# A change to a kernel

A Trainium2 kernel in raw Bass. Each change is traced through the code before it is run; then its result is given, and at the end why.

## The inputs

From the reference program:

~~~python
kernel_name = 'mk_recurrent_d1_jaxref_r8_216fce'
_drawn_inputs = setup_inputs
def setup_inputs(seed: int=0):
    np.random.seed(seed)
    _w = jnp.asarray
    def _L0_attn_setup():
        import jax, jax.numpy as jnp
        import numpy as np
        B, T, C, H = (2, 256, 256, 16)
        HD = C // H
        BASE = 10000.0
        def _rope_tables(seq_len, d):
            p = jnp.arange(d // 2, dtype=jnp.float32)
            theta = jnp.power(BASE, -2.0 ** p / d)
            pos = jnp.arange(1, seq_len + 1, dtype=jnp.float32)[:, None]
            c = pos * theta
            ang = jnp.concatenate([c, c], axis=-1)
            return (jnp.cos(ang), jnp.sin(ang))
        def _rope(x):
            d = x.shape[-1]
            cos, sin = _rope_tables(x.shape[-2], d)
            half = d // 2
            x_rot = jnp.concatenate([-x[..., half:], x[..., :half]], axis=-1)
            return x * cos + x_rot * sin
        key = jax.random.key(seed)
        k1, k2, k3 = jax.random.split(key, 3)
        x = jax.random.normal(k1, (B, T, C), dtype=jnp.float32)
        Wqkv = jax.random.normal(k2, (3 * C, C), dtype=jnp.float32) * 0.02
        bqkv = jnp.zeros((3 * C,), dtype=jnp.float32)
        Wo = jax.random.normal(k3, (C, C), dtype=jnp.float32) * 0.02
        bo = jnp.zeros((C,), dtype=jnp.float32)
        return {'x': x, 'Wqkv': Wqkv, 'bqkv': bqkv, 'Wo': Wo, 'bo': bo}
    _L0_attn_in = _L0_attn_setup()
    def _L0_ffn_setup():
        import math
        import jax, jax.numpy as jnp
        import numpy as np
        DIM = 256
        RANK = 8
        B, T = (4, 512)
        def _orthogonal(key, n):
            a = jax.random.normal(key, (n, n), dtype=jnp.float32)
            q, r = jnp.linalg.qr(a)
            q = q * jnp.sign(jnp.diagonal(r))[None, :]
            return q
        key = jax.random.key(seed)
        kx, kf = jax.random.split(key)
        x = jax.random.normal(kx, (B, T, DIM), dtype=jnp.float32)
        fkeys = jax.random.split(kf, RANK)
        factors = jnp.stack([_orthogonal(fkeys[r], DIM) * (r + 1) ** (-0.5) for r in range(RANK)])
        bias = jnp.zeros((DIM,), dtype=jnp.float32)
        return {'x': x, 'factors': factors, 'bias': bias}
    _L0_ffn_in = _L0_ffn_setup()
    _d = {'L0_attn_x': _L0_attn_in['x'], 'L0_attn_Wqkv': _L0_attn_in['Wqkv'], 'L0_attn_bqkv': _L0_attn_in['bqkv'], 'L0_attn_Wo': _L0_attn_in['Wo'], 'L0_attn_bo': _L0_attn_in['bo'], 'L0_ffn_factors': _L0_ffn_in['factors'], 'L0_ffn_bias': _L0_ffn_in['bias']}
    _x0 = _d['L0_attn_x']
    _d['L0_attn_x'] = jax.random.normal(jax.random.fold_in(jax.random.key(seed), 1), (4, 512, 256), dtype=_x0.dtype)
    del _x0
    return _d
def setup_inputs(seed=0):
    import zlib
    import numpy as np
    out = dict(_drawn_inputs(seed))
    spreads = {'L0_attn_bqkv': (0.0, 0.754), 'L0_attn_bo': (0.0, 0.397), 'L0_ffn_bias': (0.0, 0.8)}
    factors = {'L0_attn_Wqkv': 8.0, 'L0_attn_Wo': 4.974}
    for name, (base, spread) in spreads.items():
        noise = np.random.default_rng([zlib.crc32(name.encode()), seed]).standard_normal(out[name].shape)
        drawn = base * np.exp(spread * noise) if base else spread * noise
        out[name] = jnp.asarray(drawn.astype(out[name].dtype))
    for name, factor in factors.items():
        out[name] = (out[name] * factor).astype(out[name].dtype)
    return out
~~~

## The kernel

This version passes the check below.

~~~python
from contextlib import ExitStack
import numpy as np
import concourse.bass as bass
from concourse import mybir
ALU = mybir.AluOpType
ACT = mybir.ActivationFunctionType
AX_X = mybir.AxisListType.X
F32 = mybir.dt.float32
F32R = mybir.dt.float32r
BF16 = mybir.dt.bfloat16
P = 128
B, T, C = 4, 512, 256
H, HD = 16, 16
HALF = HD // 2
RANK = 8
QT = T // P
KC = C // P
Q_PARTS = (0, 0, 1, 1, 0, 2)
K_PARTS = (0, 1, 0, 1, 2, 0)
DOT_ROWS = len(Q_PARTS) * HD
SHIFT_ROWS = 2
ROWS = DOT_ROWS + SHIFT_ROWS
GROUPS = H // 4
PAIRS = H // 2
UNITS = 2
UH = H // UNITS
UR = P // UNITS
UP = PAIRS // UNITS
UG = GROUPS // UNITS
PARITIES = 2
STACKED_PARTS = (Q_PARTS, K_PARTS)
STACK_DMAS = 2 * 5
EPS = 1e-5
MASKED = -1e30
TWO_ONES = float(np.array([0x3F803F80], np.uint32).view(np.float32)[0])
SPLIT_PRODUCTS = ((0, 0), (0, 1), (1, 0))
SCORE_BANKS = 3
EXP_BANKS = 2
WORK_BANKS = 2
X_SLOTS = 3
PROB_SLOTS = 3
MAX_CHUNKS = 11
LEAD = 0.5
EXP_CHUNKS = 5
def max_chunk(group, c):
    h = 4 * group
    if c < 4:
        return 3, [h + c]
    if c < 8:
        return 2, [h + c - 4]
    if c < 10:
        return 1, [h + 2 * (c - 8), h + 2 * (c - 8) + 1]
    return 0, [h, h + 1, h + 2, h + 3]
def exp_chunk(pair, c):
    h = 2 * pair
    if c < 2:
        return [(h + c, 0, 0)]
    if c < 4:
        return [(h + c - 2, 1, 0), (h + c - 2, 3, 3 * P)]
    return [(h, 2, 0), (h + 1, 2, 2 * P)]
def prob_place(head, key_tile):
    for c in range(EXP_CHUNKS):
        for h, j, col in exp_chunk(head // 2, c):
            if (h, j) == (head, key_tile):
                return c, col
def timed(steps, start, end):
    return [(start + (end - start) * n / len(steps), step) for n, step in enumerate(steps)]
def attention_steps(b, u):
    s = []
    for pair in range(u * UP, (u + 1) * UP):
        before = (b * PAIRS + pair) // 2 - 1
        gb, g = before // GROUPS, before % GROUPS
        for c in range(EXP_CHUNKS):
            s.append(("scores", b, pair * EXP_CHUNKS + c))
            if pair % 2 == 0 and before >= 0:
                s += {1: [("values", gb, g)], 3: [("take_o", gb, g)]}.get(c, [])
            if pair % 2 == 1 and before >= 0 and c == 0:
                s.append(("turn_o", gb, g))
    return s
def plan():
    steps = []
    for b in range(B):
        at = float(UNITS * b)
        start, span = {0: (-3.2, 0.3), 1: (-1.3, 0.9), 3: (at - 2.8, 0.8)}.get(b, (at - 3.0, 0.8))
        for share, kind, i in (
                (-0.5, "stats", 0), (-0.4, "rstd", 0), (-0.1, "normalise", 0), (0.0, "turn_x", 0), (0.05, "turn_x", 1),
                (0.15, "project_qk", 0), (0.25, "project_qk", 1), (0.3, "rotate", 0), (0.45, "high", 0),
                (0.46, "project_qk", 2), (0.48, "project_qk", 3), (0.5, "rest", 0), (0.65, "middle", 0),
                (0.68, "rotate", 1), (0.7, "low", 0), (0.9, "high", 1), (0.95, "rest", 1),
                (1.1, "middle", 1), (1.15, "low", 1)):
            steps.append((start + span * share, (kind, b, i)))
        steps.append((start - 0.8 * span if b >= X_SLOTS else -9.0, ("load", b, 0)))
        steps += [(start + 1.2 * span, ("stack", b, u)) for u in range(UNITS)]
        start, span = (at - 1.35, 0.45) if b else (-2.0, 0.15)
        steps += timed([("project_vg", b, t) for t in range(QT)] + [("gate_tanh", b, 0), ("gate", b, 0)],
                       start, start + span)
        for u in range(UNITS):
            unit = at + u
            n = UG * MAX_CHUNKS
            steps += timed([("maxima", b, i) for i in range(u * n, (u + 1) * n)], unit - 1.0 - LEAD, unit - LEAD)
            steps.append((unit - LEAD + 0.02, ("shift", b, u)))
            steps += timed(attention_steps(b, u), unit, unit + 1)
        start = at + UNITS + 0.4
        steps += timed([("turn_y", b, 0), ("turn_y", b, 1), ("project_o", b, 0), ("project_o", b, 1)],
                       start, start + 0.2)
    end = UNITS * B
    g = GROUPS - 1
    steps += timed([("values", B - 1, g), ("take_o", B - 1, g), ("turn_o", B - 1, g)], end, end + 0.1)
    return [step for _, step in sorted(steps, key=lambda s: s[0])]
WORK_KINDS = ("turn_x", "project_qk", "project_vg", "shift", "turn_o", "turn_y", "project_o")
def block_kernel(nc, x, wqk, bqk, wv, wo, factors, bias_rows, cos, sin, out):
    steps = plan()
    seen, nth, work_order = {}, {}, []
    for step in steps:
        seen[step[0]] = seen.get(step[0], 0) + 1
        nth[step] = seen[step[0]]
        if step[0] in WORK_KINDS:
            work_order.append(step)
    work_use = {step: n for n, step in enumerate(work_order)}
    def count(kind, b, i=0):
        return nth[(kind, b, i)]
    with ExitStack() as ctx:
        def sb(name, shape, dt=F32):
            return ctx.enter_context(nc.sbuf_tensor(name, shape, dt))
        def bank(name):
            return ctx.enter_context(nc.psum_tensor(name, [P, 512], F32))
        def sem(name):
            return ctx.enter_context(nc.semaphore(name))
        ident = sb("ident", [P, P])
        ident_bf = sb("ident_bf", [P, P], BF16)
        later_k = sb("later_k", [P, P], BF16)
        later_q = sb("later_q", [P, P], BF16)
        cos_t = sb("cos_t", [P, T])
        sin_t = sb("sin_t", [P, T])
        wqk_sb = sb("wqk_sb", [P, 2, KC, 4 * P], F32R)
        bqk_sb = sb("bqk_sb", [P, 4])
        wvg_sb = sb("wvg_sb", [P, 2, KC, 2 * C], F32R)
        wo_sb = sb("wo_sb", [P, 2, KC, C], F32R)
        bias_sb = sb("bias_sb", [P, 3 * C])
        xbuf = sb("xbuf", [P, X_SLOTS, QT, C])
        stats = sb("stats", [P, QT, 6])
        moments = sb("moments", [P, QT, 2])
        rstd = sb("rstd", [P, QT])
        minus_half = sb("minus_half", [P, QT])
        xn = sb("xn", [P, QT, C])
        gate_t = xn
        xnT = sb("xnT", [P, 2, KC, T], F32R)
        rotated = [sb(f"rotated_{n}", [P, 2, T]) for n in "qk"]
        by_sin = sb("by_sin", [P, 2, T])
        parts = sb("parts", [P, 2, 3, 2, T], BF16)
        qk = [[sb(f"stack_{n}{i}", [P, H, T], BF16) for n in "qk"] for i in range(2)]
        vaug = sb("vaug", [P, 2, QT, H, HD + 1])
        gate = sb("gate", [P, 2, QT, C])
        rowmax = sb("rowmax", [P, QT, H])
        shift = sb("shift", [UH, SHIFT_ROWS, T], BF16)
        probs = sb("probs", [P, PROB_SLOTS, EXP_CHUNKS, T])
        oT = sb("oT", [P, T])
        rden = sb("rden", [P, QT, 4])
        y = sb("y", [P, QT, C])
        yT = sb("yT", [P, 2, KC, T], F32R)
        result = sb("result", [P, 2, 2, C])
        stage = probs[:, :, :, :].rearrange("p a c t -> p (a c t)")
        fac_end = KC * RANK * C
        fac = stage[:, 0:fac_end].rearrange("p (k r e) -> p k r e", k=KC, r=RANK)
        raw_qk = stage[:, fac_end:fac_end + KC * 4 * P].rearrange("p (k n) -> p k n", k=KC)
        raw_v, raw_o = (stage[:, a:a + KC * C].rearrange("p (k n) -> p k n", k=KC)
                        for a in (fac_end + KC * 4 * P, fac_end + KC * (4 * P + C)))
        score_ps = [bank(f"score_ps{i}") for i in range(SCORE_BANKS)]
        exp_ps = [bank(f"exp_ps{i}") for i in range(EXP_BANKS)]
        o_ps = bank("o_ps")
        work_ps = [bank(f"work_ps{i}") for i in range(WORK_BANKS)]
        s_weights = sem("weights_loaded")
        s_vweights = sem("vg_weights_loaded")
        s_x = [sem(f"x_loaded{i}") for i in range(X_SLOTS)]
        s_consts = sem("constants_built")
        s_pool_own = sem("pool_own")
        s_dve_own = sem("dve_own")
        s_ones = sem("value_ones_set")
        s_k_ones = sem("stack_ones_set")
        s_fac = sem("factors_loaded")
        s_bias = sem("bias_loaded")
        s_factors = sem("factors_summed")
        s_split_high = sem("weights_high")
        s_split = sem("weights_split")
        s_high_x = sem("xnT_high_ready")
        s_high_y = sem("yT_high_ready")
        done_pe = {k: sem(f"pe_{k}") for k in WORK_KINDS + ("maxima", "scores", "values")}
        taken = {k: sem(f"taken_{k}") for k in WORK_KINDS + ("maxima", "scores", "take_o")}
        s_moments = sem("moments_ready")
        s_rstd = sem("rstd_ready")
        s_xn = sem("xn_ready")
        s_rotated = sem("rotated_ready")
        s_high = sem("high_ready")
        s_rest = sem("rest_ready")
        s_middle = sem("middle_ready")
        s_low = sem("low_ready")
        s_placed = [sem("high_placed"), sem("middle_placed")]
        s_stack = [[sem(f"stacked{i}_{u}") for u in range(UNITS)] for i in range(PARITIES)]
        s_shift = [[sem(f"shift_stacked{i}_{u}") for u in range(UNITS)] for i in range(PARITIES)]
        s_gate_t = sem("gate_tanh_ready")
        s_gate = sem("gate_ready")
        s_gated = sem("output_gated")
        s_result = sem("result_ready")
        s_out = [sem(f"out_stored{i}") for i in range(2)]
        x_v = x.rearrange("b (t p) c -> b p t c", p=P)
        out_v = out.rearrange("b (t p) c -> b p t c", p=P)
        def work(step):
            return work_ps[work_use[step] % WORK_BANKS]
        def wait_work_bank(pe, step):
            n = work_use[step] - WORK_BANKS
            if n >= 0:
                before = work_order[n]
                pe.wait_ge(taken[before[0]], nth[before])
        block = ctx.enter_context(nc.Block())
        @block.sync
        def _(sp):
            sp.dma_start(xbuf[:, 0], x_v[0]).then_inc(s_x[0], 16)
            sp.dma_start(raw_qk, wqk.rearrange("(k p) n -> p k n", p=P)).then_inc(s_weights, 16)
            sp.dma_start(bqk_sb[:], bqk).then_inc(s_weights, 16)
            sp.dma_start(cos_t[:], cos).then_inc(s_weights, 16)
            sp.dma_start(sin_t[:], sin).then_inc(s_weights, 16)
            sp.dma_start(raw_v, wv.rearrange("(k p) n -> p k n", p=P)).then_inc(s_vweights, 16)
            sp.dma_start(raw_o, wo.rearrange("(k p) n -> p k n", p=P)).then_inc(s_vweights, 16)
            for k in range(KC):
                sp.dma_start(fac[:, k], factors[:, k * P:(k + 1) * P, :].rearrange("r p e -> p r e")
                             ).then_inc(s_fac, 16)
            sp.dma_start(bias_sb[:], bias_rows).then_inc(s_bias, 16)
            for kind, b, i in steps:
                if kind == "load" and b > 0:
                    if b >= X_SLOTS:
                        sp.wait_ge(s_result, count("project_o", b - X_SLOTS, 1))
                    sp.dma_start(xbuf[:, b % X_SLOTS], x_v[b]).then_inc(s_x[b % X_SLOTS], 16)
                elif kind == "stack":
                    if b >= PARITIES:
                        sp.wait_ge(done_pe["scores"], count("scores", b - PARITIES, (i + 1) * UP * EXP_CHUNKS - 1))
                    kept = (("high", s_high), ("middle", s_middle), ("low", s_low))
                    stacked = s_stack[b % PARITIES][i]
                    def place(n, part):
                        name, signal = kept[part]
                        sp.wait_ge(signal, count(name, b, n))
                        row = STACKED_PARTS[n].index(part) * HD
                        for half in range(2):
                            sp.dma_start(qk[b % PARITIES][n][row + half * HALF:row + (half + 1) * HALF,
                                                             i * UH:(i + 1) * UH, :],
                                         parts[i * UR:(i + 1) * UR, n, part, half, :]
                                         ).then_inc(stacked if part == 2 else s_placed[part], 16)
                    def repeat(n, part):
                        sp.wait_ge(s_placed[part], 2 * 16 * (2 * (UNITS * b + i) + n + 1))
                        stack = qk[b % PARITIES][n][:, i * UH:(i + 1) * UH, :]
                        first, *others = (g * HD for g, held in enumerate(STACKED_PARTS[n]) if held == part)
                        for row in others:
                            sp.dma_start(stack[row:row + HD], stack[first:first + HD]).then_inc(stacked, 16)
                    place(0, 0)
                    repeat(0, 0)
                    place(0, 1)
                    place(0, 2)
                    place(1, 0)
                    repeat(0, 1)
                    place(1, 1)
                    repeat(1, 0)
                    place(1, 2)
                    repeat(1, 1)
                elif kind == "project_o":
                    n = count(kind, b, i)
                    sp.wait_ge(s_result, n)
                    sp.dma_start(out_v[b, :, 2 * i:2 * i + 2, :], result[:, i]).then_inc(s_out[i], 16)
            for i in range(2):
                sp.wait_ge(s_out[i], 16 * B)
        products = [(k, parts_of) for k in range(KC) for parts_of in SPLIT_PRODUCTS]
        @block.tensor
        def _(pe):
            for step in steps:
                kind, b, i = step
                if kind in WORK_KINDS:
                    wait_work_bank(pe, step)
                    ps = work(step)
                if kind == "turn_x":
                    if b == 0 and i == 0:
                        pe.wait_ge(s_consts, 4)
                    pe.wait_ge(s_xn, count("normalise", b))
                    for t in range(QT):
                        mm = pe.transpose(ps[:, t * P:(t + 1) * P], xn[:, t, i * P:(i + 1) * P], ident[:])
                    mm.then_inc(done_pe[kind], 1)
                elif kind == "project_qk":
                    if b == 0 and i == 0:
                        pe.wait_ge(s_split, 1)
                    pe.wait_ge(taken["turn_x"], count("turn_x", b, KC - 1))
                    for n, (k, (a, m)) in enumerate(products):
                        mm = pe.matmul(ps[:, :], wqk_sb[:, a, k, i * P:(i + 1) * P], xnT[:, m, k, :],
                                       start=(n == 0), stop=(n == len(products) - 1))
                    mm.then_inc(done_pe[kind], 1)
                elif kind == "project_vg":
                    if b == 0 and i == 0:
                        pe.wait_ge(s_split, 4)
                    for n, (k, (a, m)) in enumerate(products):
                        mm = pe.matmul(ps[:, :], xnT[:, a, k, i * P:(i + 1) * P], wvg_sb[:, m, k, :],
                                       start=(n == 0), stop=(n == len(products) - 1))
                    mm.then_inc(done_pe[kind], 1)
                elif kind == "maxima":
                    n = count(kind, b, i)
                    if n > SCORE_BANKS:
                        pe.wait_ge(taken[kind], n - SCORE_BANKS)
                    if i % (UG * MAX_CHUNKS) == 0:
                        unit = i // (UG * MAX_CHUNKS)
                        pe.wait_ge(s_stack[b % PARITIES][unit], 16 * STACK_DMAS * (b // PARITIES + 1))
                    sps = score_ps[(n - 1) % SCORE_BANKS]
                    tile, heads = max_chunk(i // MAX_CHUNKS, i % MAX_CHUNKS)
                    width = (tile + 1) * P
                    for s, h in enumerate(heads):
                        pe.matmul(sps[:, s * width:(s + 1) * width],
                                  qk[b % 2][0][0:DOT_ROWS, h, tile * P:(tile + 1) * P],
                                  qk[b % 2][1][0:DOT_ROWS, h, 0:width], start=(s == 0), stop=False)
                    diagonal = sps[:, 0:len(heads) * width].rearrange("p (h k) -> p h k", k=width)[:, :, tile * P:]
                    mm = pe.matmul(diagonal, ident_bf[:], later_k[:].unsqueeze(1).broadcast_to([P, len(heads), P]), start=False, stop=True)
                    mm.then_inc(done_pe[kind], 1)
                elif kind == "shift":
                    pe.wait_ge(taken["maxima"], count("maxima", b, (i + 1) * UG * MAX_CHUNKS - 1))
                    for t in range(QT):
                        mm = pe.transpose(ps[0:UH, t * P:(t + 1) * P], rowmax[:, t, i * UH:(i + 1) * UH], ident[:])
                    mm.then_inc(done_pe[kind], 1)
                elif kind == "scores":
                    n = count(kind, b, i)
                    if n > EXP_BANKS:
                        pe.wait_ge(taken[kind], n - EXP_BANKS)
                    if i % (UP * EXP_CHUNKS) == 0:
                        unit = i // (UP * EXP_CHUNKS)
                        pe.wait_ge(s_shift[b % PARITIES][unit], 16 * SHIFT_ROWS * (b // PARITIES + 1))
                        if b == 0 and unit == 0:
                            pe.wait_ge(s_k_ones, PARITIES)
                    eps = exp_ps[(n - 1) % EXP_BANKS]
                    blocks = exp_chunk(i // EXP_CHUNKS, i % EXP_CHUNKS)
                    for n, (h, j, col) in enumerate(blocks):
                        pe.matmul(eps[:, col:col + T - j * P],
                                  qk[b % 2][1][0:ROWS, h, j * P:(j + 1) * P],
                                  qk[b % 2][0][0:ROWS, h, j * P:T], start=(n == 0), stop=False)
                    if len(blocks) == 1:
                        diagonal = eps[:, 0:P]
                    else:
                        step_c = blocks[1][2] // P
                        diagonal = eps[:, :].rearrange("p (n q) -> p n q", q=P)[:, 0:step_c + 1:step_c, :]
                    mm = pe.matmul(diagonal, ident_bf[:], later_q[:].unsqueeze(1).broadcast_to([P, len(blocks), P]), start=False, stop=True)
                    mm.then_inc(done_pe[kind], 1)
                elif kind == "values":
                    pe.wait_ge(taken["scores"], (b * PAIRS + 2 * i + 2) * EXP_CHUNKS)
                    n = count(kind, b, i)
                    if n > 1:
                        pe.wait_ge(taken["take_o"], n - 1)
                    if i == 0:
                        pe.wait_ge(taken["project_vg"], count("project_vg", b, QT - 1))
                        if b == 0:
                            pe.wait_ge(s_ones, 2)
                    for j in range(QT):
                        for s in range(4):
                            h = 4 * i + s
                            c, col = prob_place(h, j)
                            slot = (b * PAIRS + h // 2) % PROB_SLOTS
                            mm = pe.matmul(o_ps[32 * s:32 * s + HD + 1, j * P:T], vaug[:, b % 2, j, h, :],
                                           probs[:, slot, c, col:col + T - j * P],
                                           start=(j == 0), stop=(j == QT - 1))
                    mm.then_inc(done_pe[kind], 1)
                elif kind == "turn_o":
                    pe.wait_ge(taken["take_o"], count("take_o", b, i))
                    for t in range(QT):
                        mm = pe.transpose(ps[:, t * P:(t + 1) * P], oT[:, t * P:(t + 1) * P], ident[:])
                    mm.then_inc(done_pe[kind], 1)
                elif kind == "turn_y":
                    pe.wait_ge(taken["turn_o"], count("turn_o", b, GROUPS - 1))
                    for t in range(QT):
                        mm = pe.transpose(ps[:, t * P:(t + 1) * P], y[:, t, i * P:(i + 1) * P], ident[:])
                    mm.then_inc(done_pe[kind], 1)
                elif kind == "project_o":
                    pe.wait_ge(taken["turn_y"], count("turn_y", b, KC - 1))
                    for s in range(2):
                        t = 2 * i + s
                        for n, (k, (a, m)) in enumerate(products):
                            mm = pe.matmul(ps[:, s * C:(s + 1) * C], yT[:, a, k, t * P:(t + 1) * P],
                                           wo_sb[:, m, k, :], start=(n == 0), stop=(n == len(products) - 1))
                    mm.then_inc(done_pe[kind], 1)
        weight_splits = [(raw_qk, wqk_sb[:]), (raw_v, wvg_sb[:, :, :, 0:C]), (raw_o, wo_sb[:]),
                         (fac[:, :, 0, :], wvg_sb[:, :, :, C:])]
        def rotary_step(eng, kind, b, i):
            if kind == "rotate":
                eng.wait_ge(taken["project_qk"], count("project_qk", b, 2 * i + 1))
                eng.tensor_tensor(rotated[i][:, 0, :], rotated[i][:, 0, :], by_sin[:, 1, :], ALU.subtract)
                eng.tensor_tensor(rotated[i][:, 1, :], rotated[i][:, 1, :], by_sin[:, 0, :], ALU.add
                                  ).then_inc(s_rotated, 1)
            elif kind == "rest":
                eng.wait_ge(s_high, count("high", b, i))
                eng.tensor_tensor(rotated[i][:], rotated[i][:], parts[:, i, 0], ALU.subtract
                                  ).then_inc(s_rest, 1)
            else:
                eng.wait_ge(s_middle, count("middle", b, i))
                eng.tensor_tensor(parts[:, i, 2], rotated[i][:], parts[:, i, 1], ALU.subtract
                                  ).then_inc(s_low, 1)
        @block.vector
        def _(dve):
            own = [0]
            def after(instruction):
                own[0] += 1
                instruction.then_inc(s_dve_own, 1)
                dve.wait_ge(s_dve_own, own[0])
            def split_low(n):
                raw, split = weight_splits[n]
                dve.wait_ge(s_split_high, n + 1)
                dve.tensor_tensor(split[:, 1], raw, split[:, 0].bitcast(F32), ALU.subtract).then_inc(s_split, 1)
            for step in steps:
                kind, b, i = step
                if kind in WORK_KINDS:
                    ps = work(step)
                if kind == "turn_x":
                    dve.wait_ge(s_high_x, count(kind, b, i))
                    dve.tensor_tensor(xnT[:, 1, i, :], ps[:, :], xnT[:, 0, i, :].bitcast(F32), ALU.subtract
                                      ).then_inc(taken[kind], 1)
                    if b == 0 and i == KC - 1:
                        split_low(1)
                        split_low(2)
                        dve.memset(o_ps[:, :], 0.0).then_inc(s_ones, 1)
                elif kind == "turn_y":
                    dve.wait_ge(s_high_y, count(kind, b, i))
                    dve.tensor_tensor(yT[:, 1, i, :], ps[:, :], yT[:, 0, i, :].bitcast(F32), ALU.subtract
                                      ).then_inc(taken[kind], 1)
                if kind == "stats":
                    dve.wait_ge(s_x[b % X_SLOTS], 16 * (b // X_SLOTS + 1))
                    for t in range(QT):
                        last = dve.bn_stats(stats[:, t, :], xbuf[:, b % X_SLOTS, t, :])
                    after(last)
                    for t in range(QT):
                        last = dve.bn_aggr(moments[:, t, :], stats[:, t, :])
                    last.then_inc(s_moments, 1)
                elif kind == "normalise":
                    dve.wait_ge(s_rstd, count("rstd", b))
                    if b > 0:
                        dve.wait_ge(done_pe["turn_x"], count("turn_x", b - 1, KC - 1))
                        dve.wait_ge(s_gate, b)
                    for t in range(QT):
                        last = dve.tensor_scalar(xn[:, t, :], xbuf[:, b % X_SLOTS, t, :], moments[:, t, 0:1],
                                                 rstd[:, t:t + 1], ALU.subtract, ALU.mult)
                    last.then_inc(s_xn, 1)
                    if b == 0:
                        dve.memset(vaug[:, :, :, :, HD:HD + 1], 1.0).then_inc(s_ones, 1)
                        split_low(0)
                elif kind == "project_qk":
                    n = count(kind, b, i)
                    dve.wait_ge(done_pe[kind], n)
                    if n > 2 and i % 2 == 0:
                        dve.wait_ge(s_rotated, n // 2)
                    if b > 0 and i % 2 == 0:
                        dve.wait_ge(s_low, count("low", b - 1, i // 2))
                    dve.scalar_tensor_tensor(out=rotated[i // 2][:, i % 2, :], in0=ps[:, :], scalar=bqk_sb[:, i:i + 1],
                                             in1=cos_t[:], op0=ALU.add, op1=ALU.mult)
                    dve.scalar_tensor_tensor(out=by_sin[:, i % 2, :], in0=ps[:, :], scalar=bqk_sb[:, i:i + 1],
                                             in1=sin_t[:], op0=ALU.add, op1=ALU.mult
                                             ).then_inc(taken[kind], 1)
                elif kind == "project_vg":
                    dve.wait_ge(done_pe[kind], count(kind, b, i))
                    if b == 0 and i == 0:
                        dve.wait_ge(s_bias, 16)
                    if b >= 2 and i == 0:
                        dve.wait_ge(done_pe["values"], (b - 1) * GROUPS)
                        dve.wait_ge(s_result, count("project_o", b - 2, 1))
                    dve.tensor_tensor(vaug[:, b % 2, i, :, 0:HD],
                                      ps[:, 0:C].rearrange("p (h d) -> p h d", h=H),
                                      bias_sb[:, 0:C].rearrange("p (h d) -> p h d", h=H), ALU.add)
                    dve.scalar_tensor_tensor(out=gate[:, b % 2, i, :], in0=ps[:, C:2 * C],
                                             scalar=float(RANK) ** -0.5, in1=bias_sb[:, C:2 * C],
                                             op0=ALU.mult, op1=ALU.add).then_inc(taken[kind], 1)
                elif kind in ("rotate", "rest", "low") and b == 0:
                    if kind == "low" and i == 1:
                        split_low(3)
                    rotary_step(dve, kind, b, i)
                elif kind == "maxima":
                    dve.wait_ge(done_pe[kind], count(kind, b, i))
                    if b > 0 and i % (UG * MAX_CHUNKS) == 0:
                        unit = i // (UG * MAX_CHUNKS)
                        dve.wait_ge(done_pe["shift"], count("shift", b - 1, unit))
                    sps = score_ps[(count(kind, b, i) - 1) % SCORE_BANKS]
                    tile, heads = max_chunk(i // MAX_CHUNKS, i % MAX_CHUNKS)
                    width = (tile + 1) * P
                    dve.tensor_reduce(rowmax[:, tile, heads[0]:heads[0] + len(heads)],
                                      sps[:, 0:len(heads) * width].rearrange("p (h k) -> p h k", k=width),
                                      AX_X, ALU.max).then_inc(taken[kind], 1)
                elif kind == "shift":
                    n = count(kind, b, i)
                    dve.wait_ge(done_pe[kind], n)
                    if n > 1:
                        n -= 2
                        dve.wait_ge(s_shift[n // UNITS % PARITIES][n % UNITS],
                                    16 * SHIFT_ROWS * (n // UNITS // PARITIES + 1))
                    after(dve.tensor_scalar(shift[:, 0, :], ps[0:UH, :], -1.0, None, ALU.mult))
                    dve.scalar_tensor_tensor(out=shift[:, 1, :], in0=ps[0:UH, :], scalar=-1.0,
                                             in1=shift[:, 0, :], op0=ALU.mult, op1=ALU.subtract
                                             ).then_inc(taken[kind], 1)
                elif kind == "turn_o":
                    n = count(kind, b, i)
                    dve.wait_ge(done_pe[kind], n)
                    if i == 0 and b > 0:
                        dve.wait_ge(done_pe["turn_y"], count("turn_y", b - 1, KC - 1))
                    o = ps[:, :].rearrange("p (t h d) -> p t h d", t=QT, h=4)
                    after(dve.reciprocal(rden[:], o[:, :, :, HD]))
                    dve.tensor_tensor(y[:, :, 4 * HD * i:4 * HD * (i + 1)].rearrange("p t (h d) -> p t h d", h=4),
                                      o[:, :, :, 0:HD],
                                      rden[:].unsqueeze(3).broadcast_to([P, QT, 4, HD]), ALU.mult
                                      ).then_inc(taken[kind], 1)
                    if n < B * GROUPS:
                        dve.wait_ge(taken[kind], n)
                elif kind == "project_o":
                    dve.wait_ge(done_pe[kind], count(kind, b, i))
                    if b > 0:
                        dve.wait_ge(s_out[i], 16 * b)
                    for s in range(2):
                        r = dve.tensor_tensor(result[:, i, s, :], ps[:, s * C:(s + 1) * C], bias_sb[:, 2 * C:],
                                              ALU.add)
                    r.then_inc(taken[kind], 1)
        @block.scalar
        def _(act):
            def split_high(n):
                raw, split = weight_splits[n]
                act.activation(split[:, 0], raw, ACT.Copy).then_inc(s_split_high, 1)
            act.wait_ge(s_weights, 64)
            split_high(0)
            act.wait_ge(s_vweights, 32)
            split_high(1)
            split_high(2)
            for step in steps:
                kind, b, i = step
                if kind in WORK_KINDS:
                    ps = work(step)
                if kind == "turn_x":
                    act.wait_ge(done_pe[kind], count(kind, b, i))
                    if b > 0 and i == 0:
                        act.wait_ge(done_pe["project_qk"], count("project_qk", b - 1, 3))
                        act.wait_ge(done_pe["project_vg"], count("project_vg", b - 1, QT - 1))
                    act.activation(xnT[:, 0, i, :], ps[:, :], ACT.Copy).then_inc(s_high_x, 1)
                elif kind == "high":
                    n = count(kind, b, i)
                    act.wait_ge(s_rotated, n)
                    if b > 0:
                        for u in range(UNITS):
                            act.wait_ge(s_stack[(b - 1) % PARITIES][u],
                                        16 * STACK_DMAS * ((b - 1) // PARITIES + 1))
                    act.activation(parts[:, i, 0], rotated[i][:], ACT.Copy).then_inc(s_high, 1)
                elif kind == "middle":
                    if b == 0 and i == 0:
                        act.wait_ge(s_factors, 1)
                        split_high(3)
                    act.wait_ge(s_rest, count(kind, b, i))
                    act.activation(parts[:, i, 1], rotated[i][:], ACT.Copy).then_inc(s_middle, 1)
                elif kind == "gate_tanh":
                    act.wait_ge(taken["project_vg"], count("project_vg", b, QT - 1))
                    act.wait_ge(done_pe["turn_x"], count("turn_x", b, KC - 1))
                    act.activation(gate_t[:], gate[:, b % 2], ACT.Tanh, scale=0.5).then_inc(s_gate_t, 1)
                elif kind == "scores":
                    n = count(kind, b, i)
                    act.wait_ge(done_pe[kind], n)
                    pair = b * PAIRS + i // EXP_CHUNKS
                    if b == 0 and i == 0:
                        act.wait_ge(s_split, 4)
                    if pair >= PROB_SLOTS and i % EXP_CHUNKS == 0:
                        act.wait_ge(done_pe["values"], (pair - PROB_SLOTS) // 2 + 1)
                    act.activation(probs[:, pair % PROB_SLOTS, i % EXP_CHUNKS, :],
                                   exp_ps[(n - 1) % EXP_BANKS][:, :], ACT.Exp, scale=float(HD) ** -0.5
                                   ).then_inc(taken[kind], 1)
                elif kind == "shift":
                    act.wait_ge(taken["shift"], count("shift", b, i))
                    for r in range(SHIFT_ROWS):
                        act.dma_start(qk[b % PARITIES][0][DOT_ROWS + r:DOT_ROWS + r + 1, i * UH:(i + 1) * UH, :],
                                      shift[:, r, :]).then_inc(s_shift[b % PARITIES][i], 16)
                elif kind == "take_o":
                    n = count(kind, b, i)
                    act.wait_ge(done_pe["values"], n)
                    if n > 1:
                        act.wait_ge(done_pe["turn_o"], n - 1)
                    act.activation(oT[:], o_ps[:, :], ACT.Copy).then_inc(taken[kind], 1)
                elif kind == "turn_y":
                    act.wait_ge(done_pe[kind], count(kind, b, i))
                    if b > 0 and i == 0:
                        act.wait_ge(done_pe["project_o"], count("project_o", b - 1, 1))
                    act.activation(yT[:, 0, i, :], ps[:, :], ACT.Copy).then_inc(s_high_y, 1)
        @block.gpsimd
        def _(pool):
            own = [0]
            def after(instruction):
                own[0] += 1
                instruction.then_inc(s_pool_own, 1)
                pool.wait_ge(s_pool_own, own[0])
            after(pool.memset(ident[:], 0.0))
            pool.affine_select(out=ident[:], in_=ident[:], compare_op=ALU.not_equal, fill=1.0, base=0,
                               pattern=[[-1, P]], channel_multiplier=1).then_inc(s_consts, 1)
            pool.wait_ge(s_consts, 1)
            pool.tensor_copy(ident_bf[:], ident[:]).then_inc(s_consts, 1)
            pool.memset(later_k[:], 0.0)
            after(pool.memset(later_q[:], 0.0))
            pool.affine_select(out=later_k[:], in_=later_k[:], compare_op=ALU.is_ge, fill=MASKED, base=0,
                               pattern=[[-1, P]], channel_multiplier=1).then_inc(s_consts, 1)
            pool.affine_select(out=later_q[:], in_=later_q[:], compare_op=ALU.is_ge, fill=MASKED, base=0,
                               pattern=[[1, P]], channel_multiplier=-1).then_inc(s_consts, 1)
            after(pool.memset(minus_half[:], -0.5))
            def set_up():
                pool.wait_ge(s_fac, 16 * KC)
                half = RANK // 2
                while half > 1:
                    after(pool.tensor_tensor(fac[:, :, 0:half, :], fac[:, :, 0:half, :],
                                             fac[:, :, half:2 * half, :], ALU.add))
                    half //= 2
                pool.tensor_tensor(fac[:, :, 0, :], fac[:, :, 0, :], fac[:, :, 1, :],
                                   ALU.add).then_inc(s_factors, 1)
                pool.wait_ge(s_factors, 1)
                for n in range(PARITIES):
                    pool.memset(qk[n][1][DOT_ROWS:ROWS, :, :].bitcast(F32), TWO_ONES).then_inc(s_k_ones, 1)
                    pool.wait_ge(s_k_ones, n + 1)
            for kind, b, i in steps:
                if kind == "rstd":
                    pool.wait_ge(s_moments, b + 1)
                    if b > 0:
                        pool.wait_ge(s_xn, count("normalise", b - 1))
                    after(pool.tensor_scalar(rstd[:], moments[:, :, 1], EPS, None, ALU.add))
                    pool.tensor_tensor(rstd[:], rstd[:], minus_half[:], ALU.pow).then_inc(s_rstd, 1)
                    if b == 0:
                        set_up()
                elif kind in ("rotate", "rest", "low") and b > 0:
                    rotary_step(pool, kind, b, i)
                elif kind == "gate":
                    pool.wait_ge(s_gate_t, b + 1)
                    after(pool.tensor_scalar(gate_t[:], gate_t[:], 0.5, 0.5, ALU.mult, ALU.add))
                    pool.tensor_tensor(gate[:, b % 2], gate[:, b % 2], gate_t[:], ALU.mult
                                       ).then_inc(s_gate, 1)
                elif kind == "project_o":
                    n = count(kind, b, i)
                    pool.wait_ge(taken[kind], n)
                    pool.wait_ge(s_gate, b + 1)
                    pool.tensor_tensor(result[:, i], result[:, i], gate[:, b % 2, 2 * i:2 * i + 2, :],
                                       ALU.mult).then_inc(s_gated, 1)
                    pool.wait_ge(s_gated, n)
                    pool.tensor_tensor(result[:, i], result[:, i], xbuf[:, b % X_SLOTS, 2 * i:2 * i + 2, :],
                                       ALU.add).then_inc(s_result, 1)
def rope_tables():
    p = np.arange(HALF, dtype=np.float32)
    theta = np.power(np.float32(10000.0), -np.float32(2.0) ** p / np.float32(HD)).astype(np.float32)
    pos = np.arange(1, T + 1, dtype=np.float32)
    angle = (np.tile(np.repeat(theta, UH), UNITS)[:, None] * pos[None, :]).astype(np.float32)
    return np.cos(angle.astype(np.float64)).astype(np.float32), np.sin(angle.astype(np.float64)).astype(np.float32)
def kernel(L0_attn_x, L0_attn_Wqkv, L0_attn_bqkv, L0_attn_Wo, L0_attn_bo, L0_ffn_factors, L0_ffn_bias):
    import concourse.bacc as bacc
    from concourse.bass_utils import run_bass_kernel_spmd as run
    w = np.ascontiguousarray(L0_attn_Wqkv)
    bqkv = np.ascontiguousarray(L0_attn_bqkv)
    order = np.arange(2 * C).reshape(2, UNITS, UH, 2, HALF).transpose(0, 3, 1, 4, 2).reshape(-1)
    cos, sin = rope_tables()
    arrays = {
        "x": np.ascontiguousarray(L0_attn_x),
        "wqk": np.ascontiguousarray(w[order].T),
        "bqk": np.ascontiguousarray(bqkv[order].reshape(4, P).T),
        "wv": np.ascontiguousarray(w[2 * C:].T),
        "wo": np.ascontiguousarray(np.asarray(L0_attn_Wo).T),
        "factors": np.ascontiguousarray(L0_ffn_factors),
        "bias_rows": np.ascontiguousarray(np.broadcast_to(
            np.concatenate([bqkv[2 * C:], np.asarray(L0_ffn_bias), np.asarray(L0_attn_bo)]), (P, 3 * C))),
        "cos": cos,
        "sin": sin,
    }
    nc = bacc.Bacc("TRN2", target_bir_lowering=False, num_devices=1)
    args = [nc.dram_tensor(n, a.shape, mybir.dt.from_np(a.dtype), kind="ExternalInput").ap()
            for n, a in arrays.items()]
    out = nc.dram_tensor("out", (B, T, C), F32, kind="ExternalOutput").ap()
    block_kernel(nc, *args, out)
    return run(nc, [arrays], core_ids=[0]).results[0]["out"]
~~~

## The check

Each version is built for the chip and then run in the instruction-level simulator with its race detector on. The run must end, and the outputs must be finite and agree with the reference within bounds. A version can fail by a data race, a semaphore race, a deadlock, NaN or inf, wrong values, a read of memory that it has not written, or a refusal by the build. The simulator fills memory that was never written with NaN and refuses most reads of bytes that still belong to an earlier tile.

## Change 1, to the kernel above

~~~diff
--- before.py
+++ after.py
@@ -40,7 +40,6 @@
 X_SLOTS = 3
 PROB_SLOTS = 3
 MAX_CHUNKS = 11
-LEAD = 0.5
 EXP_CHUNKS = 5
 def max_chunk(group, c):
     h = 4 * group
@@ -72,37 +71,39 @@
         gb, g = before // GROUPS, before % GROUPS
         for c in range(EXP_CHUNKS):
             s.append(("scores", b, pair * EXP_CHUNKS + c))
-            if pair % 2 == 0 and before >= 0:
-                s += {1: [("values", gb, g)], 3: [("take_o", gb, g)]}.get(c, [])
-            if pair % 2 == 1 and before >= 0 and c == 0:
-                s.append(("turn_o", gb, g))
+            if before >= 0:
+                s += [(kind, gb, g) for kind, at in VALUES_AT if at == (pair % 2, c)]
     return s
+PROJECT = ((-3.2, 0.3), (-1.3, 0.9), (1.0, 0.8), (3.2, 0.8))
+PROJECT_VG = ((-2.0, 0.15), (0.65, 0.45), (2.65, 0.45), (4.65, 0.45))
+GATE = (-1.85, 0.95, 2.95, 4.95)
+OUTPUT = (2.4, 4.4, 6.4, 8.4)
+MAXIMA = ((-1.5, -0.5), (-0.5, 0.5), (0.5, 1.5), (1.5, 2.5), (2.5, 3.5), (3.5, 4.5), (4.5, 5.5), (5.5, 6.5))
+VALUES_AT = (("values", (0, 1)), ("take_o", (0, 3)), ("turn_o", (1, 0)))
+CHAIN_FIRST = (("stats", 0, -0.5), ("rstd", 0, -0.4), ("normalise", 0, -0.1), ("turn_x", 0, 0.0), ("turn_x", 1, 0.05),
+               ("project_qk", 0, 0.15), ("project_qk", 1, 0.25), ("rotate", 0, 0.3), ("high", 0, 0.45),
+               ("project_qk", 2, 0.46), ("project_qk", 3, 0.48), ("rest", 0, 0.5), ("middle", 0, 0.65),
+               ("rotate", 1, 0.68), ("low", 0, 0.7), ("high", 1, 0.9), ("rest", 1, 0.95),
+               ("middle", 1, 1.1), ("low", 1, 1.15), ("stack", 0, 1.2), ("stack", 1, 1.21))
+CHAIN = CHAIN_FIRST
 def plan():
     steps = []
     for b in range(B):
-        at = float(UNITS * b)
-        start, span = {0: (-3.2, 0.3), 1: (-1.3, 0.9), 3: (at - 2.8, 0.8)}.get(b, (at - 3.0, 0.8))
-        for share, kind, i in (
-                (-0.5, "stats", 0), (-0.4, "rstd", 0), (-0.1, "normalise", 0), (0.0, "turn_x", 0), (0.05, "turn_x", 1),
-                (0.15, "project_qk", 0), (0.25, "project_qk", 1), (0.3, "rotate", 0), (0.45, "high", 0),
-                (0.46, "project_qk", 2), (0.48, "project_qk", 3), (0.5, "rest", 0), (0.65, "middle", 0),
-                (0.68, "rotate", 1), (0.7, "low", 0), (0.9, "high", 1), (0.95, "rest", 1),
-                (1.1, "middle", 1), (1.15, "low", 1)):
-            steps.append((start + span * share, (kind, b, i)))
+        start, span = PROJECT[b]
+        steps += [(start + span * share, (kind, b, i)) for kind, i, share in (CHAIN if b else CHAIN_FIRST)]
         steps.append((start - 0.8 * span if b >= X_SLOTS else -9.0, ("load", b, 0)))
-        steps += [(start + 1.2 * span, ("stack", b, u)) for u in range(UNITS)]
-        start, span = (at - 1.35, 0.45) if b else (-2.0, 0.15)
-        steps += timed([("project_vg", b, t) for t in range(QT)] + [("gate_tanh", b, 0), ("gate", b, 0)],
-                       start, start + span)
+        start, span = PROJECT_VG[b]
+        steps += timed([("project_vg", b, t) for t in range(QT)], start, start + span)
+        steps += [(GATE[b], ("gate_tanh", b, 0)), (GATE[b], ("gate", b, 0))]
         for u in range(UNITS):
-            unit = at + u
+            unit = UNITS * b + u
             n = UG * MAX_CHUNKS
-            steps += timed([("maxima", b, i) for i in range(u * n, (u + 1) * n)], unit - 1.0 - LEAD, unit - LEAD)
-            steps.append((unit - LEAD + 0.02, ("shift", b, u)))
+            start, end = MAXIMA[unit]
+            steps += timed([("maxima", b, i) for i in range(u * n, (u + 1) * n)], start, end)
+            steps.append((end + 0.02, ("shift", b, u)))
             steps += timed(attention_steps(b, u), unit, unit + 1)
-        start = at + UNITS + 0.4
         steps += timed([("turn_y", b, 0), ("turn_y", b, 1), ("project_o", b, 0), ("project_o", b, 1)],
-                       start, start + 0.2)
+                       OUTPUT[b], OUTPUT[b] + 0.2)
     end = UNITS * B
     g = GROUPS - 1
     steps += timed([("values", B - 1, g), ("take_o", B - 1, g), ("turn_o", B - 1, g)], end, end + 0.1)
~~~

### Trace

1. The diff, hunk by hunk.
 - `LEAD` goes; its uses were the maxima and shift times in `plan`.
 - `attention_steps` takes the places of `values`, `take_o` and `turn_o` from `VALUES_AT` (banks `o_ps`, work banks, `oT`).
 - New tables: `PROJECT`, `PROJECT_VG`, `GATE`, `OUTPUT`, `MAXIMA`, `CHAIN_FIRST`, `CHAIN`.
 - The chain of each batch is built from a table, with the two `stack` steps at shares 1.2 and 1.21 (stack buffers, `s_stack`, `s_placed`).
 - `project_vg` is timed as a list of four steps; `gate_tanh` and `gate` get their own time from `GATE` (`gate`, `gate_t`, which is `xn`, `s_gate_t`, `s_gate`).
 - Maxima, shift and output times come from tables (score banks, work banks, `y`, `yT`).
 No engine body changes. Every engine walks the sorted `steps`, so only relative order can alter.

2. Names. `plan` no longer reads `LEAD`, and no other printed line does. `VALUES_AT` is defined after `attention_steps` but at module level before any call. The tuple order `for kind, i, share in` fits entries such as `("stats", 0, -0.5)`. Nothing fails at this point.

3. Does `VALUES_AT` move a step? Even pair, c=1 gives `values`; even pair, c=3 gives `take_o`; odd pair, c=0 gives `turn_o`. The old code gave the same three after the same scores. For b=0, unit 0 there are 20 scores and 3 extras from pairs 2 and 3, 23 steps, spaced 1/23 as before. Identical.

4. Chain times. Old starts: b=0 (-3.2, 0.3), b=1 (-1.3, 0.9), b=2 4-3.0 = 1.0 with 0.8, b=3 6-2.8 = 3.2 with 0.8. `PROJECT` has the same pairs. Only stack unit 1 moves by 0.01 of a span: for b=1 from -0.22 to -0.211. That is an SP step whose waits are on `s_high`, `s_middle`, `s_low` and its own placements, all from earlier chain shares. Unit 1 is still issued after unit 0, so the `s_placed` counts `2 * 16 * (2 * (UNITS * b + i) + n + 1)` keep their order. Closed.

5. Maxima and output. Old maxima ran from unit-1.5 to unit-0.5: unit 0 gives (-1.5, -0.5), unit 7 gives (5.5, 6.5), equal to `MAXIMA`. Shift is end+0.02, equal to unit-0.5+0.02. Output starts were 2b+2.4: 2.4, 4.4, 6.4, 8.4, equal to `OUTPUT`. No shift of order.

6. Value and gate projection. Starts and spans are unchanged: 0.65 and 0.45 for b=1. However, the old `timed` list had six entries, so the spacing was 0.45/6 = 0.075: projections at 0.65, 0.725, 0.8, 0.875, tanh 0.95, gate 1.025. The new list has four, spacing 0.1125: projections at 0.65, 0.7625, 0.875, 0.9875. Tanh and gate are at 0.95. So `("gate_tanh", 1, 0)` and `("gate", 1, 0)` now precede `("project_vg", 1, 3)` in the list.
 For b=0 the projections are at -2.0, -1.9625, -1.925, -1.8875 and the gate at -1.85, still last.

7. Does the tanh before the last projection stall by itself? ScalarE at tanh waits `act.wait_ge(taken["project_vg"], count("project_vg", b, QT - 1))`, value 8 for b=1. The count comes from `nth` over the whole list, so it is right despite the order. Between 0.95 and 0.9875 the PE has maxima step 10 of unit 2, at 0.9545, and scores step 22 of 23, at 0.9565, the 20th scores chunk; they wait for `taken["maxima"]` 52, which VectorE gave before 0.92, and for `taken["scores"]` 18, which ScalarE gave earlier. The PE could pass them, so that inversion alone closes without a cycle, provided VectorE can reach projection 3.

8. Can VectorE reach projection 3 of b=1? Its steps between 0.875 and 0.9875 must be listed. Maxima of unit 2 run from 0.5 to 1.5 and depend on PE and VectorE, with stacks of b=1 loaded from chain steps before 0. The b=2 chain gives stats at 1.0-0.4 = 0.6, rstd at 0.68, and normalise at 1.0-0.08 = 0.92. So `("normalise", 2, 0)` lies before `("project_vg", 1, 3)` at 0.9875. Under the old spacing it lay after it, 0.875 against 0.92.

9. What normalise of b=2 waits for on VectorE: `dve.wait_ge(s_rstd, ...)`, value 3; `dve.wait_ge(done_pe["turn_x"], count("turn_x", b - 1, KC - 1))`, value 4, done long before; and `dve.wait_ge(s_gate, b)`, value 2. That wait protects `xn`, which is also `gate_t`.
 `s_gate` is incremented once per gate step, on GpSimd: batch 0 gives 1, batch 1 gives 2. Value 2 therefore needs the gate of b=1.

10. Follow it. GpSimd at gate b=1 does `pool.wait_ge(s_gate_t, b + 1)`, value 2. `s_gate_t` reaches 2 only by ScalarE's tanh for b=1, which waits for `taken["project_vg"]` at 8. The only increment of it is VectorE's `scalar_tensor_tensor(out=gate[:, b % 2, i, :], ...)` in each projection step. Before normalise, VectorE has made four for b=0 and three for b=1, total 7. The eighth stands behind the normalise wait in VectorE's own stream. The Trainium skill's page on the architecture gives each engine its own instruction stream, synchronised only by semaphores, so nothing moves the eighth ahead of the wait.
 The cycle is: VectorE at `s_gate >= 2`, GpSimd at `s_gate_t >= 2`, ScalarE at `taken["project_vg"] >= 8`, back to VectorE. No schedule avoids it.

11. Does an earlier place stop first? Normalise of b=1 is at -1.3-0.09 = -1.39 and needs `s_gate` 1. The b=0 projections end at -1.8875 and its gate is at -1.85, both before. It passes. For b=3, normalise is at 3.12 and the last b=2 projection at 2.9875, also in order. The b=2 case is the only inversion with that wait.

12. Does a race come before the hang? Up to 0.92 the waits that guard reused buffers are intact: `wait_work_bank` follows the new `work_order`, which PE and the takers share, and `gate_t` is written only after `done_pe["turn_x"]` for its batch. No removed wait or new unguarded access appears, and the build has no new kind of operand to refuse.

13. Weighing. Steps 2 to 5 are equal re-encodings. The sole real change is the spacing of `project_vg` from sixths to quarters of its span, which puts projection 3 of batch 1 behind normalise of batch 2. Step 10 is certain on every schedule, and nothing else was found ahead of it. The forecast is a deadlock, in which the simulator stops with VectorE, ScalarE and GpSimd waiting and the PE stalled behind them.

Verdict before the run: it deadlocks (chance of passing: 2 in 100).

### Result

The version deadlocked.

~~~text
DeadlockException: Deadlock detected!
simulate(): machine quiescent with 39 timeline(s) still parked — deadlock:
  core 0 I-178: parked on SemWait { wait: SyncWait { sync_type: semaphore, id: 141, ant_name: Some("high_ready"), wait_mode: sem_ge_imm, wait_value: Some(5), wait_reg: None }, receive_overhead_ns: 0 }
  core 0 I-2648: parked on SemWait { wait: SyncWait { sync_type: semaphore, id: 156, ant_name: Some("gate_ready"), wait_mode: sem_ge_imm, wait_value: Some(2), wait_reg: None }, receive_overhead_ns: 7 }
  core 0 I-3233: parked on SemWait { wait: SyncWait { sync_type: semaphore, id: 129, ant_name: Some("taken_project_vg"), wait_mode: sem_ge_imm, wait_value: Some(8), wait_reg: None }, receive_overhead_ns: 4 }
  core 0 I-3733: parked on SemWait { wait: SyncWait { sync_type: semaphore, id: 155, ant_name: Some("gate_tanh_ready"), wait_mode: sem_ge_imm, wait_value: Some(2), wait_reg: None }, receive_overhead_ns: 35 }
[cut]
~~~

## Trying a fix

Step 10 found it: `gate_ready` 2, `taken_project_vg` 8 and `gate_tanh_ready` 2 are its three waits; `high_ready` 5 waits downstream. Four-entry timing needs two thirds of each old span. Shortening `PROJECT_VG` restores projection order for every batch and keeps the separate `GATE` times.

~~~diff
--- before.py
+++ after.py
@@ -76,5 +76,5 @@
     return s
 PROJECT = ((-3.2, 0.3), (-1.3, 0.9), (1.0, 0.8), (3.2, 0.8))
-PROJECT_VG = ((-2.0, 0.15), (0.65, 0.45), (2.65, 0.45), (4.65, 0.45))
+PROJECT_VG = ((-2.0, 0.1), (0.65, 0.3), (2.65, 0.3), (4.65, 0.3))
 GATE = (-1.85, 0.95, 2.95, 4.95)
 OUTPUT = (2.4, 4.4, 6.4, 8.4)
~~~

Batch 1 now projects at 0.65, 0.725, 0.8 and 0.875, before normalise of batch 2 at 0.92, so `taken_project_vg` can reach 8 and release tanh and gate. Gate at 0.95 follows tanh by stable sorting. Batch 2's projection 2 and stats of batch 3 nearly tie at 2.8, but neither waits for the other. No buffer or count changes, so a hidden second fault is unlikely. Chance of passing: 96 in 100.

The patched version passed the check.

The pass confirms that the shorter projection spans remove the hang; the patched version was not run on a chip. The patch cures the fault: projection 3 of batch 1 is again listed before the wait that depends on it, and no wait is added or removed. It gives up only the change's wider projection spacing. The spans of batches 0, 2 and 3 were not tested alone. The try's "No buffer or count changes" holds for the declarations and the increments only: against change 1, `project_vg` 2 of batches 2 and 3 is listed before a `turn_o` step again (2.8 against 2.8077 and 4.8 against 4.8077), so the two swap work banks, back to the order of the kernel that passed.

## Why change 1 failed

The deciding rule is code order plus the Trainium skill's architecture page: each engine has its own instruction stream, synchronised only through semaphores. An increment on which a wait depends must not stand behind that wait in the same stream. Before the change, the six-entry spacing alone protected these lines; the `s_gate` wait was already there. A chip would therefore hang too (not run).

The trace in hindsight. The forecast was right. Step 10 decided it; steps 6 and 8 supplied the inversion, 0.9875 against 0.92.

Step 13 is false in "The sole real change is the spacing of `project_vg`". The batch 1 `gate` step also moved, from 1.025 to 0.95, and `stack` unit 1 of batch 1 moved from -0.22 to -0.211, as step 4 itself says, so "Steps 2 to 5 are equal re-encodings" does not hold either. Neither makes the cycle: the patched version keeps both moves and passes. Step 4 leaves out that from batch 2 on a `stack` step also waits for `done_pe["scores"]`; the order of SP's steps is unchanged, so nothing turns on it.

The result bears out step 11: batch 1's `normalise` passed, since the parked wait is for value 2.

To carry over. When a change re-times a list of steps that every engine walks in order, recompute the spacing from the new entry count. Then check, for each wait in an engine's stream, that no increment on which it depends, directly or through the other engines, comes later in that same stream.
